# A change to a kernel

A Trainium2 kernel in Tile for eight cores. Each change is traced through the code before it is run; then its result is given, and at the end why.

## The inputs

From the reference program:

~~~python
kernel_name = 'mk_rec_standalone_d1_rec_r8_c9d8d2'
_drawn_inputs = setup_float32
def setup_float32(seed: int=0):
    np.random.seed(seed)
    _w = jnp.asarray
    def _rec_inputs():
        import jax
        import jax.numpy as jnp
        _rk = jax.random.key(0)
        r_x = -0.0002422 + 0.999987 * jax.random.normal(jax.random.fold_in(_rk, 1), (2048, 50, 32), jnp.float32)
        return r_x
    r_x = _rec_inputs()
    def _L0_rec_setup():
        import jax, jax.numpy as jnp
        import numpy as np
        B, N, D, T, HOPS = (2048, 50, 32, 2, 1)
        key = jax.random.key(0)
        ks = jax.random.split(key, 12)
        s = 0.05
        return {'x': jax.random.normal(ks[0], (B, N, D), jnp.float32), 'masker_param': jax.random.normal(ks[1], (T, N * D, N * N), jnp.float32) * s, 'masker_bias': jax.random.normal(ks[2], (T, N * N), jnp.float32) * s, 'weight': jax.random.normal(ks[3], (HOPS, D, D), jnp.float32) * s, 'w_ih': jax.random.normal(ks[4], (3 * D, D), jnp.float32) * s, 'w_hh': jax.random.normal(ks[5], (3 * D, D), jnp.float32) * s, 'b_ih': jax.random.normal(ks[6], (3 * D,), jnp.float32) * s, 'b_hh': jax.random.normal(ks[7], (3 * D,), jnp.float32) * s, 'bn_gamma': jnp.ones((T * N * D,), jnp.float32), 'bn_beta': jnp.zeros((T * N * D,), jnp.float32), 'ln_gamma': jnp.ones((T, N, D), jnp.float32), 'ln_beta': jnp.zeros((T, N, D), jnp.float32), 'attn_w': jax.random.normal(ks[8], (1, D), jnp.float32) * s, 'attn_b': jax.random.normal(ks[9], (1,), jnp.float32) * s}
    _L0_rec_all = _L0_rec_setup()
    _L0_rec_in = {k: v for k, v in _L0_rec_all.items() if k in ('masker_param', 'masker_bias', 'weight', 'w_ih', 'w_hh', 'b_ih', 'b_hh', 'bn_gamma', 'bn_beta', 'ln_gamma', 'ln_beta', 'attn_w', 'attn_b')}
    del _L0_rec_all
    return {'r_x': r_x, 'L0_rec_masker_param': _L0_rec_in['masker_param'], 'L0_rec_masker_bias': _L0_rec_in['masker_bias'], 'L0_rec_weight': _L0_rec_in['weight'], 'L0_rec_w_ih': _L0_rec_in['w_ih'], 'L0_rec_w_hh': _L0_rec_in['w_hh'], 'L0_rec_b_ih': _L0_rec_in['b_ih'], 'L0_rec_b_hh': _L0_rec_in['b_hh'], 'L0_rec_bn_gamma': _L0_rec_in['bn_gamma'], 'L0_rec_bn_beta': _L0_rec_in['bn_beta'], 'L0_rec_ln_gamma': _L0_rec_in['ln_gamma'], 'L0_rec_ln_beta': _L0_rec_in['ln_beta'], 'L0_rec_attn_w': _L0_rec_in['attn_w'], 'L0_rec_attn_b': _L0_rec_in['attn_b']}
def setup_float32(seed=0):
    import zlib
    import numpy as np
    out = dict(_drawn_inputs(seed))
    spreads = {'L0_rec_bn_gamma': (1.0, 0.2),
     'L0_rec_bn_beta': (0.0, 0.1),
     'L0_rec_ln_gamma': (1.0, 0.2),
     'L0_rec_ln_beta': (0.0, 0.1)}
    factors = {'L0_rec_masker_param': 4.958,
     'L0_rec_masker_bias': 8.0,
     'L0_rec_b_ih': 5.531,
     'L0_rec_b_hh': 5.806}
    for name, (base, spread) in spreads.items():
        noise = np.random.default_rng([zlib.crc32(name.encode()), seed]).standard_normal(out[name].shape)
        drawn = base * np.exp(spread * noise) if base else spread * noise
        out[name] = jnp.asarray(drawn.astype(out[name].dtype))
    for name, factor in factors.items():
        out[name] = (out[name] * factor).astype(out[name].dtype)
    return out
def setup_inputs():
    return {k: jnp.asarray(v).astype(jnp.bfloat16) for k, v in setup_float32(0).items()}
~~~

## The kernel

This version passes the check below.

~~~python
import numpy as np
import concourse.bass as bass
import concourse.tile as tile
from concourse import mybir
from concourse.masks import make_identity
F32 = mybir.dt.float32
BF = mybir.dt.bfloat16
AF = mybir.ActivationFunctionType
OP = mybir.AluOpType
AX = mybir.AxisListType
ET = mybir.EngineType
def input_shard_spec():
    return {"r_x": (("core_a", "core_b", "hbm"), None, None)}
def bcast(ap, axis, n):
    a = ap.unsqueeze(axis)
    shape = list(a.shape)
    shape[axis] = n
    return a.to_broadcast(shape)
def kernel(tc, ins, outs):
    nc = tc.nc
    with (
        tc.sbuf_pool(name="const", bufs=1) as cp,
        tc.sbuf_pool(name="wpool", bufs=3) as wpool,
        tc.sbuf_pool(name="work", bufs=3) as wk,
        tc.sbuf_pool(name="big", bufs=1) as bg,
        tc.psum_pool(name="psum", bufs=8) as pp,
        tc.manual_schedule(engines={ET.PE, ET.Pool, ET.Activation, ET.DVE}),
    ):
        body(nc, tc, ins, outs, cp, wpool, wk, bg, pp)
def body(nc, tc, ins, outs, cp, wpool, wk, bg, pp):
    out = outs[0]
    x = ins["r_x"]
    wp = ins["L0_rec_masker_param"]
    wb = ins["L0_rec_masker_bias"]
    NB, N, D, T = 256, 50, 32, 2
    ND = N * D
    NP = 25
    NL = 50
    GRP = [list(range(8))]
    PH = [(0, 20), (20, 40), (40, 50)]
    Y = bg.tile([128, 2, 2, 32, 50], BF, name="Y")
    Yf = Y[:].rearrange("p t h d n -> p (t h d n)")
    x_sb = Yf[:, 3200:6400].rearrange("p (h e) -> p h e", h=2)
    xr3 = x.rearrange("(p h) n d -> h p (n d)", h=2)
    nc.sync.dma_start(out=x_sb[:, 0, :], in_=xr3[0])
    wtiles = {}
    def load_w(Q, split=False):
        L0, L1 = 4 * Q, min(4 * Q + 4, NL)
        w = wpool.tile([128, 13, 400], BF, name="w")
        for t in range(T):
            a, b = max(L0, NP * t), min(L1, NP * t + NP)
            if a >= b:
                continue
            o = slice(100 * (a - L0), 100 * (b - L0))
            s = wp[t, :, 100 * (a - NP * t) : 100 * (b - NP * t)]
            nc.sync.dma_start(out=w[:, 0:6, o], in_=s[0:768, :].rearrange("(k p) f -> p k f", p=128))
            nc.sync.dma_start(out=w[:, 6:12, o], in_=s[768:1536, :].rearrange("(k p) f -> p k f", p=128))
            if split:
                nc.sync.dma_start(out=x_sb[:, 1, :], in_=xr3[1])
            nc.sync.dma_start(out=w[0:64, 12, o], in_=s[1536:1600, :])
            nc.sync.dma_start(
                out=w[64:65, 12, o], in_=wb[t : t + 1, 100 * (a - NP * t) : 100 * (b - NP * t)]
            )
        wtiles[Q] = w
    load_w(0, split=True)
    load_w(1)
    load_w(2)
    ident = cp.tile([128, 128], BF, name="ident")
    make_identity(nc, ident[:])
    wsm = cp.tile([96, 3, D], BF, name="wsm")
    nc.vector.memset(wsm[:], 0.0)
    nc.gpsimd.dma_start(out=wsm[0:96, 0, :], in_=ins["L0_rec_w_ih"][:, :])
    nc.gpsimd.dma_start(out=wsm[0:96, 1, :], in_=ins["L0_rec_w_hh"][:, :])
    nc.gpsimd.dma_start(out=wsm[0:32, 2, :], in_=ins["L0_rec_weight"][0, :, :])
    bb = cp.tile([3, 2, D], BF, name="bb")
    nc.gpsimd.dma_start(out=bb[:, 0, :], in_=ins["L0_rec_b_ih"].rearrange("(g d) -> g d", g=3))
    nc.gpsimd.dma_start(out=bb[:, 1, :], in_=ins["L0_rec_b_hh"].rearrange("(g d) -> g d", g=3))
    awr = cp.tile([1, 33], BF, name="awr")
    nc.gpsimd.dma_start(out=awr[:, 0:32], in_=ins["L0_rec_attn_w"][:, :])
    nc.gpsimd.dma_start(out=awr[:, 32:33], in_=ins["L0_rec_attn_b"].rearrange("(o d) -> o d", o=1))
    h_sb = bg.tile([128, NL, 128], BF, name="h_sb")
    nat = h_sb[0:50, 0:4, :].rearrange("p v (h e) -> p v h e", h=2)
    nc.gpsimd.dma_start(
        out=nat[:, 0, 0, :], in_=ins["L0_rec_bn_gamma"].rearrange("(l e) -> l e", e=64)
    )
    nc.gpsimd.dma_start(
        out=nat[:, 1, 0, :], in_=ins["L0_rec_bn_beta"].rearrange("(l e) -> l e", e=64)
    )
    lnp = [ins["L0_rec_ln_gamma"], ins["L0_rec_ln_beta"]]
    for k in range(2):
        nc.gpsimd.dma_start(
            out=nat[:, 2 + k, 0, :], in_=lnp[k].rearrange("t (p r) d -> (t p) (r d)", r=2)
        )
    xblk = bg.tile([128, 128, 2, 64], BF, name="xblk")
    xbz = xblk[:].rearrange("p b s e -> p (b s e)").bitcast(F32)
    nc.gpsimd.memset(xbz[:, 0:4096], 0.0)
    zero = cp.tile([128, 1], F32, name="zero")
    nc.vector.memset(zero[:], 0.0)
    nc.scalar.copy(xbz[:, 4096:8192].unsqueeze(1), bcast(zero[:], 2, 4096))
    CL = cp.tile([100, 2, 2, 2, 32], BF, name="CL")
    nc.vector.memset(CL[:], 0.0)
    onh = cp.tile([100, 2], BF, name="onh")
    xn = x.rearrange("(p h) n d -> h n p d", h=2)
    def load_xb(h, r):
        with nc.allow_non_contiguous_dma(reason="64 B rows of x"):
            nc.sync.dma_start(
                out=xblk[64 * r : 64 * r + 50, :, 1 - h, 32 * r : 32 * r + 32], in_=xn[h]
            )
    def load_cl():
        for k in range(2):
            for h in range(2):
                nc.sync.dma_start(
                    out=CL[50 * h : 50 * h + 50, :, h, k, :], in_=lnp[k].rearrange("t n d -> n t d")
                )
    load_xb(0, 0)
    adjb = []
    for s in range(3):
        a = bg.tile([128, 2, 8, 64], BF, name=f"adj{s}")
        nc.vector.memset(a[:, :, :, 50:64], 0.0)
        adjb.append(a)
    xT = bg.tile([128, 13, 2, 128], BF, name="xT")
    nc.vector.memset(xT[64:128, 12, :, :], 0.0)
    nc.vector.memset(xT[64:65, 12, :, :], 1.0)
    def x_trans(h):
        for g in range(0, 13, 4):
            n = min(4, 13 - g)
            pt = pp.tile([128, 8, 128], BF, name="ps")
            for s in range(n):
                kt = g + s
                w = 128 if kt < 12 else 64
                nc.tensor.transpose(pt[0:w, s, :], x_sb[:, h, kt * 128 : kt * 128 + w], ident[:])
            if g == 12:
                nc.vector.tensor_copy(xT[0:64, 12, h, :], pt[0:64, 0, :])
            else:
                nc.vector.tensor_copy(xT[:, g : g + n, h, :], pt[:, 0:n, :])
    def warm(n):
        pt = pp.tile([128, 8, 128], BF, name="ps")
        for s in range(n):
            nc.tensor.transpose(pt[:, s % 8, :], ident[:], ident[:])
    warm(22)
    x_trans(0)
    warm(18)
    adjT = bg.tile([128, NL, 2, 128], BF, name="adjT")
    GA = [bg.tile([128, NL, 128], BF, name=f"GA{i}") for i in range(2)]
    xG = bg.tile([128, 28, 128], BF, name="xG")
    def main(Q, h, mid=None):
        npr = min(4, NL - 4 * Q)
        nn, nw = 2 * npr, 100 * npr
        w = wtiles[Q]
        ps = pp.tile([128, 512], F32, name="ps")
        for kt in range(13):
            K = 128 if kt < 12 else 65
            nc.tensor.matmul(
                ps[:, 0:nw], lhsT=xT[0:K, kt, h, :], rhs=w[0:K, kt, 0:nw],
                start=(kt == 0), stop=(kt == 12),
            )
            if kt == 6 and mid is not None:
                mid()
        a = adjb[Q % 3]
        nc.scalar.activation(
            a[:, h, 0:nn, 0:50], ps[:, 0:nw].rearrange("p (n m) -> p n m", m=50), AF.Relu
        )
    def norm(Q, split=False):
        npr = min(4, NL - 4 * Q)
        nn = 2 * npr
        a = adjb[Q % 3]
        rs = wk.tile([128, 2, 8], F32, name="rs")
        for hs in ([slice(0, 1), slice(1, 2)] if split else [slice(0, 2)]):
            nc.vector.tensor_reduce(out=rs[:, hs, 0:nn], in_=a[:, hs, 0:nn, 0:50], axis=AX.X, op=OP.add)
            nc.vector.tensor_scalar(rs[:, hs, 0:nn], rs[:, hs, 0:nn], 1e-6, None, op0=OP.add)
            nc.vector.reciprocal(rs[:, hs, 0:nn], rs[:, hs, 0:nn])
            for h in range(hs.start, hs.stop):
                eng = nc.gpsimd if (not split and True) else nc.vector
                eng.tensor_tensor(
                    a[:, h, 0:nn, 0:50], a[:, h, 0:nn, 0:50], bcast(rs[:, h, 0:nn], 2, 50), op=OP.mult
                )
    def trans(Q):
        npr = min(4, NL - 4 * Q)
        a = adjb[Q % 3]
        pt = pp.tile([128, 8, 128], BF, name="ps")
        for s in range(npr):
            for h in range(2):
                nc.tensor.transpose(
                    pt[:, 2 * s + h, :], a[:, h, 2 * s : 2 * s + 2, :].rearrange("p a m -> p (a m)"),
                    ident[:],
                )
        nc.vector.tensor_copy(
            adjT[:, 4 * Q : 4 * Q + npr].rearrange("p l h b -> p (l h) b"), pt[:, 0 : 2 * npr, :]
        )
    def agg(ph, b0, nb):
        L0, L1 = PH[ph]
        n2 = 2 * (L1 - L0)
        ps = pp.tile([128, 512], F32, name="ps")
        for i in range(nb):
            nc.tensor.matmul(
                ps[:, i * n2 : i * n2 + n2],
                lhsT=xblk[:, b0 + i].rearrange("p s e -> p (s e)"),
                rhs=adjT[:, L0:L1, :, b0 + i], start=True, stop=True,
            )
        pv = ps[:, 0 : nb * n2].rearrange("p (b l h) -> p l h b", b=nb, h=2)
        nc.vector.tensor_copy(GA[1][0:64, L0:L1, b0 : b0 + nb], pv[0:64, :, 1, :])
        nc.scalar.copy(GA[0][64:128, L0:L1, b0 : b0 + nb], pv[64:128, :, 0, :])
    stt = [cp.tile([128, 2, b - a], F32, name=f"stt{i}") for i, (a, b) in enumerate(PH)]
    gst = {}
    bst = [cp.tile([128, b - a, 6], F32, name=f"bst{i}") for i, (a, b) in enumerate(PH)]
    def ginfo(Q):
        L0 = 4 * Q
        npr = min(4, NL - L0)
        ph = [i for i, (a, b) in enumerate(PH) if a <= L0 < b][0]
        p0 = L0 if L0 < 25 else L0 - 25
        return L0, L0 + npr, npr, npr * 128, ph, L0 - PH[ph][0], p0
    def gA(Q):
        L0, L1, npr, e, ph, lo, p0 = ginfo(Q)
        pg = [pp.tile([128, 512], F32, name="ps") for _ in range(3)]
        for g in (0, 2, 1):
            for s in range(2):
                nc.tensor.matmul(
                    pg[g][64 * s : 64 * s + 64, 0:e], lhsT=WS[:, s, g, :], rhs=GA[s][:, L0:L1, :],
                    start=True, stop=True,
                )
        r_ = wk.tile([128, 512], BF, name="r_")
        z_ = wk.tile([128, 512], BF, name="z_")
        p_ = wk.tile([128, 512], BF, name="p_")
        nc.scalar.activation(r_[:, 0:e], pg[0][:, 0:e], AF.Sigmoid, bias=bias[:, 0:1])
        nc.scalar.activation(p_[:, 0:e], pg[2][:, 0:e], AF.Identity, bias=bias[:, 2:3])
        nc.vector.tensor_mul(r_[:, 0:e], p_[:, 0:e], r_[:, 0:e])
        nc.scalar.activation(z_[:, 0:e], pg[1][:, 0:e], AF.Sigmoid, bias=bias[:, 1:2])
        gst[Q] = (r_, z_, p_)
    def gB(Q):
        L0, L1, npr, e, ph, lo, p0 = ginfo(Q)
        r_, z_, p_ = gst[Q]
        n_ = wk.tile([128, 512], BF, name="n_")
        xv = xG[:, p0 : p0 + npr, :].rearrange("p l b -> p (l b)")
        hv = h_sb[:, L0:L1, :].rearrange("p l b -> p (l b)")
        nc.scalar.activation(n_[:, 0:e], r_[:, 0:e], AF.Tanh)
        nc.vector.tensor_sub(p_[:, 0:e], xv, n_[:, 0:e])
        nc.vector.tensor_mul(p_[:, 0:e], z_[:, 0:e], p_[:, 0:e])
        nc.vector.tensor_add(hv, n_[:, 0:e], p_[:, 0:e])
        gst[Q] = n_
    def gC(Q):
        L0, L1, npr, e, ph, lo, p0 = ginfo(Q)
        d_ = gst[Q]
        if Q < 12:
            for j in range(npr):
                nc.vector.bn_stats(out=bst[ph][:, lo + j, :], in_=h_sb[:, L0 + j, :])
            return
        nc.vector.tensor_reduce(
            out=stt[ph][:, 0, lo : lo + npr], in_=h_sb[:, L0:L1, :], axis=AX.X, op=OP.add
        )
        for j in range(npr):
            nc.scalar.activation(
                d_[:, j * 128 : j * 128 + 128], h_sb[:, L0 + j, :], AF.Square,
                accum_out=stt[ph][:, 1, lo + j : lo + j + 1],
            )
    def fin(ph, lo=0, hi=None):
        hi = PH[ph][1] - PH[ph][0] if hi is None else hi
        n = hi - lo
        bv = bst[ph][:, lo:hi, :].rearrange("p l (e k) -> p (l e) k", e=2)
        tq = cp.tile([128, n, 2], F32, name=f"tq{ph}")
        tqv = tq[:].rearrange("p l e -> p (l e)")
        nc.vector.tensor_mul(tqv, bv[:, :, 1], bv[:, :, 1])
        nc.vector.tensor_tensor(stt[ph][:, 0, lo:hi], bst[ph][:, lo:hi, 1], bst[ph][:, lo:hi, 4], op=OP.add)
        nc.vector.scalar_tensor_tensor(tqv, in0=tqv, scalar=64.0, in1=bv[:, :, 2], op0=OP.mult, op1=OP.add)
        nc.vector.tensor_scalar_mul(stt[ph][:, 0, lo:hi], stt[ph][:, 0, lo:hi], 64.0)
        nc.vector.tensor_tensor(stt[ph][:, 1, lo:hi], tq[:, :, 0], tq[:, :, 1], op=OP.add)
    ab_ = {}
    mhalf = cp.tile([128, 20], F32, name="mhalf")
    nc.vector.memset(mhalf[:], -0.5)
    def bn_exchange(ph):
        nc2 = 2 * (PH[ph][1] - PH[ph][0])
        stall = cp.tile([128, 8, nc2], F32, name=f"stall{ph}")
        with tc.collective(replica_groups=GRP, shared_outs=[stall[:]], sems=1) as cc:
            (recv,) = cc.sems
            cc.remote_dma_broadcast_einops(
                stall[:], stt[ph][:].rearrange("p a b -> p (a b)"), remote_sem=recv,
                repeat="R p f -> S p R f",
            )
            cc.wait_inc(recv, 16, acquire=[stall[:]])
        ab_[ph] = stall
    def bn_coef(ph):
        L0, L1 = PH[ph]
        n = L1 - L0
        stall = ab_[ph]
        sg = cp.tile([128, 2 * n], F32, name=f"sg{ph}")
        nc.vector.tensor_reduce(
            out=sg[:], in_=stall[:].rearrange("p r f -> p f r"), axis=AX.X, op=OP.add
        )
        pf = pp.tile([128, 512], F32, name="ps")
        nc.tensor.matmul(pf[:, 0 : 2 * n], lhsT=Ff[:], rhs=sg[:], start=True, stop=True)
        mean = cp.tile([128, n], F32, name=f"mean{ph}")
        nc.vector.tensor_scalar_mul(mean[:], pf[:, 0:n], 1.0 / 2048)
        m2 = cp.tile([128, n], F32, name=f"m2{ph}")
        nc.vector.tensor_mul(m2[:], mean[:], mean[:])
        var = cp.tile([128, n], F32, name=f"var{ph}")
        nc.vector.scalar_tensor_tensor(
            var[:], in0=pf[:, n : 2 * n], scalar=1.0 / 2048, in1=m2[:], op0=OP.mult, op1=OP.subtract
        )
        nc.vector.tensor_scalar(var[:], var[:], 0.0, 1e-5, op0=OP.max, op1=OP.add)
        a_ = cp.tile([128, n], F32, name=f"a{ph}")
        nc.gpsimd.tensor_tensor(a_[:], var[:], mhalf[:, 0:n], op=OP.pow)
        ab_[ph] = (a_, mean)
    def bn_coef2(ph):
        L0, L1 = PH[ph]
        n = L1 - L0
        a_, mean = ab_[ph]
        nc.vector.tensor_mul(a_[:], a_[:], prm[:, 0, L0:L1])
        c_ = cp.tile([128, n], F32, name=f"c{ph}")
        nc.vector.tensor_mul(c_[:], a_[:], mean[:])
        nc.vector.tensor_sub(c_[:], prm[:, 1, L0:L1], c_[:])
        ab_[ph] = (a_, c_)
    S = cp.tile([128, NL, 8], F32, name="S")
    XE = ["p", "vavp", "vap"]
    def yprep(ph, lo, hi):
        L0 = PH[ph][0]
        a_, c_ = ab_[ph]
        for L in range(lo, hi):
            k = L - L0
            e = XE[ph][k % len(XE[ph])]
            if e == "a":
                nc.scalar.activation(
                    h_sb[:, L, :], h_sb[:, L, :], AF.Identity, scale=a_[:, k : k + 1], bias=c_[:, k : k + 1]
                )
            else:
                eng = nc.gpsimd if e == "p" else nc.vector
                eng.tensor_scalar(
                    h_sb[:, L, :], h_sb[:, L, :], a_[:, k : k + 1], c_[:, k : k + 1], op0=OP.mult, op1=OP.add
                )
        q_ = adjT[:, lo:hi, 0, :]
        if ph == 0:
            nc.gpsimd.tensor_mul(q_, h_sb[:, lo:hi, :], h_sb[:, lo:hi, :])
        else:
            nc.vector.tensor_mul(q_, h_sb[:, lo:hi, :], h_sb[:, lo:hi, :])
    def ystage(ph, lo, hi):
        n = hi - lo
        t, p0 = lo // 25, lo % 25
        q_ = adjT[:, lo:hi, 0, :]
        ps = pp.tile([128, 512], F32, name="ps")
        pv = ps[:, 0 : n * 136].rearrange("p (l e) -> p l e", e=136)
        for j in range(n):
            nc.tensor.matmul(pv[:, j, 0:134], lhsT=h_sb[:, lo + j, :], rhs=DG[:, lo + j, :], start=True, stop=True)
            nc.tensor.matmul(pv[:, j, 134:136], lhsT=q_[:, j, :], rhs=m2b[:], start=True, stop=True)
        nc.vector.tensor_copy(S[:, lo:hi, :], pv[:, :, 128:136])
        nc.scalar.copy(
            Y[:, t, :, :, 2 * p0 : 2 * p0 + 2 * n].rearrange("p h d (l r) -> p l (h d) r", r=2),
            pv[:, :, 0:128].rearrange("p l (e r) -> p l e r", r=2),
        )
    main(0, 0, mid=lambda: x_trans(1))
    main(0, 1)
    norm(0)
    identf = cp.tile([128, 128], F32, name="identf")
    nc.vector.tensor_copy(identf[:], ident[:])
    Ff = cp.tile([128, 128], F32, name="Ff")
    for h in range(2):
        nc.vector.tensor_add(Ff[:, 64 * h : 64 * h + 64], identf[:, 0:64], identf[:, 64:128])
    m4 = cp.tile([128, 4], F32, name="m4")
    nc.vector.tensor_reduce(
        out=m4[:], in_=ident[:].rearrange("p (q d) -> p q d", q=4), axis=AX.X, op=OP.add
    )
    on1 = cp.tile([100, 2], F32, name="on1")
    nc.vector.tensor_reduce(out=on1[:, 0:1], in_=ident[0:100, 0:50], axis=AX.X, op=OP.add)
    nc.vector.tensor_reduce(out=on1[:, 1:2], in_=ident[0:100, 50:100], axis=AX.X, op=OP.add)
    nc.vector.tensor_copy(onh[:], on1[:])
    m2b = cp.tile([128, 2], BF, name="m2b")
    nc.vector.tensor_copy(m2b[:, 0:1], m4[:, 0:1])
    nc.vector.tensor_add(m2b[:, 0:1], m4[:, 0:1], m4[:, 1:2])
    nc.vector.tensor_add(m2b[:, 1:2], m4[:, 2:3], m4[:, 3:4])
    ones_f = cp.tile([128, 128], BF, name="ones_f")
    nc.vector.memset(ones_f[:], 1.0)
    xg_s = Yf[:, 0:3200].rearrange("b (p h e) -> b p h e", p=25, h=2)
    nc.gpsimd.tensor_copy(
        xg_s.rearrange("b p h e -> b h p e"), x_sb.rearrange("b h (p e) -> b h p e", e=64)
    )
    main(1, 0)
    bsum = cp.tile([3, 4, D], F32, name="bsum")
    bs1 = cp.tile([3, D], F32, name="bs1")
    nc.vector.tensor_add(bs1[:], bb[:, 0, :], bb[:, 1, :])
    nc.vector.tensor_copy(bsum[:], bcast(bs1[:], 1, 4))
    awq = cp.tile([1, 4, D], BF, name="awq")
    nc.vector.tensor_copy(awq[:], bcast(awr[:, 0:32], 1, 4))
    natr = h_sb[0:50, 4:8, :].rearrange("p v (h e) -> p v h e", h=2)
    nc.vector.tensor_copy(natr, bcast(nat[:, :, 0, :], 2, 2))
    whr = cp.tile([96, 4, D], BF, name="whr")
    nc.vector.tensor_copy(whr[:], bcast(wsm[0:96, 1, :], 1, 4))
    pt = pp.tile([128, 8, 128], BF, name="ps")
    nc.tensor.transpose(pt[:, 0, 0:96], whr[:].rearrange("p r d -> p (r d)"), ident[0:96, 0:96])
    nc.tensor.transpose(pt[0:32, 1, 0:96], wsm[0:96, 0, :], ident[0:96, 0:96])
    nc.tensor.transpose(pt[0:32, 2, 0:32], wsm[0:32, 2, :], ident[0:32, 0:32])
    whh = cp.tile([128, 96], BF, name="whh")
    wihT = cp.tile([32, 96], BF, name="wihT")
    wT = cp.tile([32, 4, 32], BF, name="wT")
    nc.vector.tensor_copy(whh[:], pt[:, 0, 0:96])
    nc.vector.tensor_copy(wihT[:], pt[0:32, 1, 0:96])
    nc.vector.tensor_copy(wT[:], bcast(pt[0:32, 2, 0:32], 1, 4))
    main(1, 1)
    norm(1)
    pw = pp.tile([128, 512], F32, name="ps")
    nc.tensor.matmul(pw[:, 0:96], lhsT=wT[:].rearrange("p r d -> p (r d)"), rhs=wihT[:], start=True, stop=True)
    nc.tensor.matmul(
        pw[:, 96:99], lhsT=bsum[:].rearrange("p r d -> p (r d)"), rhs=identf[0:3, 0:3], start=True, stop=True
    )
    nc.tensor.matmul(
        pw[:, 99:100], lhsT=awq[:].rearrange("p r d -> p (r d)"), rhs=ones_f[0:1, 0:1], start=True, stop=True
    )
    nc.tensor.matmul(pw[:, 100:101], lhsT=ones_f[0:1, :], rhs=awr[:, 32:33], start=True, stop=True)
    wgi = cp.tile([128, 96], BF, name="wgi")
    nc.vector.tensor_copy(wgi[:], pw[:, 0:96])
    bias = cp.tile([128, 5], F32, name="bias")
    nc.vector.tensor_copy(bias[:], pw[:, 96:101])
    pt = pp.tile([128, 8, 128], BF, name="ps")
    for v in range(4):
        nc.tensor.transpose(pt[:, v, 0:50], natr[:, v].rearrange("p h e -> p (h e)"), ident[0:50, 0:50])
    prm = cp.tile([128, 4, 50], F32, name="prm")
    nc.vector.tensor_copy(prm[:], pt[:, 0:4, 0:50])
    WS = cp.tile([128, 2, 3, 64], BF, name="WS")
    nc.vector.memset(WS[:], 0.0)
    for s in range(2):
        for r in range(4):
            src = whh if (r < 2) == (s == 0) else wgi
            nc.gpsimd.tensor_copy(
                WS[32 * r : 32 * r + 32, s, :, 32 * (r % 2) : 32 * (r % 2) + 32],
                src[32 * r : 32 * r + 32, :].rearrange("p (g d) -> p g d", g=3),
            )
    load_w(3)
    load_xb(0, 1)
    trans(0)
    lga = cp.tile([128, 50], F32, name="lga")
    nc.vector.tensor_scalar_mul(lga[:], prm[:, 2, :], bias[:, 3:4])
    lba = cp.tile([128, 50], F32, name="lba")
    nc.vector.tensor_scalar_mul(lba[:], prm[:, 3, :], bias[:, 3:4])
    identp = cp.tile([128, 128], BF, name="identp")
    nc.gpsimd.tensor_copy(
        identp[:].rearrange("p (h d r) -> p h d r", h=2, r=2),
        ident[:].rearrange("p (h r d) -> p h d r", h=2, r=2),
    )
    DG = cp.tile([128, 50, 134], BF, name="DG")
    km = cp.tile([64, 2, 50, 2], BF, name="km")
    nc.vector.tensor_tensor(km[:, 0], bcast(lga[0:64, :], 2, 2), bcast(m4[0:64, 0:2], 1, 50), op=OP.mult)
    nc.vector.tensor_tensor(km[:, 1], bcast(lba[0:64, :], 2, 2), bcast(m4[0:64, 0:2], 1, 50), op=OP.mult)
    def xg_trans(g):
        n = min(8, 25 - g)
        pt = pp.tile([128, 8, 128], BF, name="ps")
        for s in range(n):
            nc.tensor.transpose(pt[:, s, :], xg_s[:, g + s].rearrange("b h e -> b (h e)"), ident[:])
        nc.scalar.copy(xG[:, g : g + n, :], pt[:, 0:n, :])
    main(2, 0)
    xg_trans(0)
    xg_trans(8)
    main(2, 1)
    norm(2)
    load_w(4)
    load_xb(1, 0)
    xg_trans(16)
    xg_trans(24)
    trans(1)
    nc.gpsimd.tensor_copy(xG[:, 25:28, :], xG[:, 0:3, :])
    def ga_copy(s, t):
        o = slice(64 * s, 64 * s + 64)
        nc.gpsimd.tensor_copy(GA[s][o, 25 * t : 25 * t + 25, :], xG[o, 0:25, :])
    dgl = list(range(0, 50, 10))
    def dg_piece():
        if dgl:
            l = dgl.pop(0)
            nc.gpsimd.tensor_tensor(
                DG[:, l : l + 10, 0:128], bcast(identp[:], 1, 10), bcast(prm[:, 2, l : l + 10], 2, 128), op=OP.mult
            )
    ga_copy(0, 0)
    main(3, 0)
    pk = pp.tile([128, 512], F32, name="ps")
    nc.tensor.matmul(
        pk[:, 0:200], lhsT=ones_f[0:64, :], rhs=km[:].rearrange("p k l r -> p (k l r)"), start=True, stop=True
    )
    k2 = cp.tile([128, 2, 50], F32, name="k2")
    k3 = cp.tile([128, 2, 50], F32, name="k3")
    nc.vector.tensor_copy(k2[:].rearrange("p t n -> p (t n)"), pk[:, 0:100])
    nc.vector.tensor_scalar(k3[:].rearrange("p t n -> p (t n)"), pk[:, 100:200], bias[:, 4:5], None, op0=OP.add)
    main(3, 1)
    norm(3)
    ga_copy(1, 0)
    load_w(5)
    load_xb(1, 1)
    trans(2)
    nc.vector.tensor_tensor(
        DG[:, :, 128:132], bcast(lga[:], 2, 4), bcast(m4[:], 1, 50), op=OP.mult
    )
    nc.vector.tensor_copy(DG[:, :, 132:134], bcast(m2b[:], 1, 50))
    main(4, 0)
    main(4, 1)
    norm(4)
    dg_piece()
    load_w(6)
    load_cl()
    trans(3)
    side = []
    def run_side(n):
        for _ in range(n):
            if side:
                side.pop(0)()
    def agg_jobs(ph, nb):
        return [lambda b0=b0: agg(ph, b0, min(nb, 128 - b0)) for b0 in range(0, 128, nb)]
    def step(Q, per):
        main(Q, 0)
        run_side(per)
        main(Q, 1)
        norm(Q, split=(Q == 12))
        if Q + 2 < 13:
            load_w(Q + 2)
        trans(Q - 1)
        run_side(per)
    def flush():
        while side:
            side.pop(0)()
    def y_jobs(ph):
        lo, hi = PH[ph]
        cuts = [(l, min(l + 3, e)) for b, e in ((lo, min(hi, 25)), (max(lo, 25), hi)) for l in range(b, e, 3)]
        prep = [lambda a=a, b=b: yprep(ph, a, b) for a, b in cuts]
        post = [lambda a=a, b=b: ystage(ph, a, b) for a, b in cuts]
        return prep, post
    def run(jobs):
        for j in jobs:
            j()
    pr0, po0 = y_jobs(0)
    pr1, po1 = y_jobs(1)
    pr2, po2 = y_jobs(2)
    def exe(jobs):
        for j in jobs:
            if isinstance(j, list):
                run(j)
            elif isinstance(j, tuple):
                j[0](*j[1:])
            else:
                j()
    def half(Q, h, *jobs, mid=None):
        main(Q, h, mid=None if mid is None else lambda: exe(mid))
        if h == 1:
            norm(Q, split=(Q == 12))
            if Q + 2 < 13:
                load_w(Q + 2)
        exe(jobs)
    half(5, 0)
    half(5, 1, (trans, 4), dg_piece)
    aj = agg_jobs(0, 12)
    half(6, 0, aj[3:6], mid=aj[0:3])
    half(6, 1, (trans, 5), aj[9:], dg_piece, mid=aj[6:9])
    half(7, 0, (gA, 0))
    half(7, 1, (trans, 6), (gB, 0), (gA, 1), dg_piece)
    half(8, 0, (gB, 1), (gC, 0), (gA, 2))
    half(8, 1, (trans, 7), (gB, 2), (gC, 1), (ga_copy, 0, 1), mid=[(gA, 3)])
    half(9, 0, (gB, 3), (gC, 2), (gA, 4), dg_piece)
    half(9, 1, (trans, 8), (gB, 4), (gC, 3), (gC, 4), (fin, 0), (bn_exchange, 0), (ga_copy, 1, 1))
    half(10, 0)
    aj = agg_jobs(1, 12)
    half(10, 1, (trans, 9))
    half(11, 0, aj[3:6], mid=[aj[0:3], (bn_coef, 0)])
    half(11, 1, (bn_coef2, 0), aj[9:], (trans, 10), pr0[0:3], mid=aj[6:9])
    half(12, 0, (gB, 5), (gA, 6), mid=[(gA, 5)])
    half(12, 1, pr0[3:], (gA, 7))
    trans(11)
    gB(6)
    gC(5)
    gA(8)
    trans(12)
    gB(7)
    aj = agg_jobs(2, 24)
    gA(9)
    run(aj[0:2])
    gC(6)
    gB(8)
    run(aj[2:4])
    gC(7)
    gB(9)
    run(aj[4:])
    gC(8)
    gA(10)
    gC(9)
    gA(11)
    gB(10)
    fin(1)
    bn_exchange(1)
    gA(12)
    run(po0[0:3])
    gB(11)
    gC(10)
    gB(12)
    gC(11)
    gC(12)
    fin(2, 0, 8)
    bn_exchange(2)
    run(po0[3:])
    bn_coef(1)
    bn_coef2(1)
    run(pr1[0:4])
    bn_coef(2)
    run(po1[0:2])
    run(pr1[4:])
    run(po1[2:])
    bn_coef2(2)
    run(pr2)
    run(po2)
    warm(30)
    s12 = cp.tile([128, 2, 2], F32, name="s12")
    nc.vector.tensor_reduce(
        out=s12[:].rearrange("p k h -> p (k h)"), in_=S[:, :, 4:8].rearrange("p l k -> p k l"), axis=AX.X, op=OP.add
    )
    nlmu = cp.tile([128, 2], F32, name="nlmu")
    nc.vector.tensor_scalar_mul(nlmu[:], s12[:, 0, :], -1.0 / (T * ND))
    lm2 = cp.tile([128, 2], F32, name="lm2")
    nc.vector.tensor_mul(lm2[:], nlmu[:], nlmu[:])
    lvar = cp.tile([128, 2], F32, name="lvar")
    nc.vector.scalar_tensor_tensor(
        lvar[:], in0=s12[:, 1, :], scalar=1.0 / (T * ND), in1=lm2[:], op0=OP.mult, op1=OP.subtract
    )
    nc.vector.tensor_scalar(lvar[:], lvar[:], 0.0, 1e-5, op0=OP.max, op1=OP.add)
    lrs = cp.tile([128, 2], F32, name="lrs")
    nc.gpsimd.tensor_tensor(lrs[:], lvar[:], mhalf[:, 0:2], op=OP.pow)
    sc = cp.tile([128, 2, 2, 50], F32, name="sc")
    for h in range(2):
        nc.vector.scalar_tensor_tensor(
            sc[:, :, h, :].rearrange("p t (l r) -> p t l r", r=2),
            in0=k2[:].rearrange("p t (l r) -> p t l r", r=2), scalar=nlmu[:, h : h + 1],
            in1=S[:, :, 2 * h : 2 * h + 2].rearrange("p (t l) r -> p t l r", t=2), op0=OP.mult, op1=OP.add,
        )
    for h in range(2):
        nc.vector.scalar_tensor_tensor(
            sc[:, :, h, :], in0=sc[:, :, h, :], scalar=lrs[:, h : h + 1], in1=k3[:], op0=OP.mult, op1=OP.add
        )
    mx = cp.tile([128, 2, 2], F32, name="mx")
    nc.vector.tensor_reduce(out=mx[:], in_=sc[:], axis=AX.X, op=OP.max)
    nc.vector.tensor_tensor(sc[:], sc[:], bcast(mx[:], 3, 50), op=OP.subtract)
    ew = cp.tile([128, 2, 2, 50], BF, name="ew")
    nc.scalar.activation(ew[:], sc[:], AF.Exp)
    acc = pp.tile([128, 512], F32, name="ps")
    pt = pp.tile([128, 8, 128], BF, name="ps")
    for t in range(T):
        nc.tensor.transpose(pt[0:100, t, :], ew[:, t].rearrange("p h n -> p (h n)"), ident[:])
    eT = cp.tile([100, 2, 128], BF, name="eT")
    nc.scalar.copy(eT[:], pt[0:100, 0:2, :])
    pb = pp.tile([128, 512], F32, name="ps")
    for t in range(T):
        nc.tensor.matmul(
            pb[:, 128 * t : 128 * t + 128], lhsT=eT[:, t, :],
            rhs=CL[:, t].rearrange("p h k d -> p (h k d)"), start=True, stop=True,
        )
        nc.tensor.matmul(pb[:, 256 + 2 * t : 258 + 2 * t], lhsT=eT[:, t, :], rhs=onh[:], start=True, stop=True)
    pbs = cp.tile([128, 260], F32, name="pbs")
    nc.scalar.copy(pbs[:], pb[:, 0:260])
    fin_ = {}
    def rsm_block():
        rsm = cp.tile([128, 2, 2], F32, name="rsm")
        nc.vector.reciprocal(rsm[:].rearrange("p t h -> p (t h)"), pbs[:, 256:260])
        kk = cp.tile([128, 2, 2], F32, name="kk")
        nc.gpsimd.tensor_tensor(kk[:], rsm[:], bcast(lrs[:], 1, 2), op=OP.mult)
        nk = cp.tile([128, 2, 2], F32, name="nk")
        nc.gpsimd.tensor_tensor(nk[:], kk[:], bcast(nlmu[:], 1, 2), op=OP.mult)
        pbv = pbs[:, 0:256].rearrange("p (g k d) -> p g k d", k=2, d=32)
        f1 = cp.tile([128, 2, 2, 32], F32, name="f1")
        f1v = f1[:].rearrange("p t h d -> p (t h) d")
        f2 = cp.tile([128, 4, 32], F32, name="f2")
        nc.gpsimd.tensor_tensor(
            f1v, pbv[:, :, 0, :], bcast(nk[:].rearrange("p t h -> p (t h)"), 2, 32), op=OP.mult
        )
        nc.gpsimd.tensor_tensor(
            f2[:], pbv[:, :, 1, :], bcast(rsm[:].rearrange("p t h -> p (t h)"), 2, 32), op=OP.mult
        )
        nc.gpsimd.tensor_tensor(f1v, f1v, f2[:], op=OP.add)
        fin_["kk"], fin_["f1"] = kk, f1
    n0 = 0
    for pc in (14, 14, 12, 10):
        yv = Y[:, :, :, :, n0 : n0 + pc].rearrange("p t h d n -> p (t h) d n")
        ev = ew[:, :, :, n0 : n0 + pc].rearrange("p t h n -> p (t h) n")
        nc.vector.tensor_tensor(yv, yv, bcast(ev, 2, 32), op=OP.mult)
        for n in range(n0, n0 + pc):
            nc.tensor.matmul(
                acc[:, 0:128], lhsT=ident[:], rhs=Y[:, :, :, :, n].rearrange("p t h d -> p (t h d)"),
                start=(n == 0), stop=(n == 49),
            )
        n0 += pc
        if n0 == 28:
            rsm_block()
    kk, f1 = fin_["kk"], fin_["f1"]
    f3 = cp.tile([128, 4, 32], F32, name="f3")
    nc.vector.tensor_tensor(
        f3[:], acc[:, 0:128].rearrange("p (g d) -> p g d", d=32),
        bcast(kk[:].rearrange("p t h -> p (t h)"), 2, 32), op=OP.mult,
    )
    fo = cp.tile([128, 2, 2, 32], BF, name="fo")
    nc.vector.tensor_tensor(
        fo[:].rearrange("p h t d -> p t h d"), f3[:].rearrange("p (t h) d -> p t h d", t=2), f1[:], op=OP.add
    )
    oall = cp.tile([128, 8, 128], BF, name="oall")
    with tc.collective(replica_groups=GRP, shared_outs=[oall[:]], sems=1) as cc:
        (recv,) = cc.sems
        cc.remote_dma_broadcast_einops(
            oall[:], fo[:].rearrange("p h t d -> p (h t d)"), remote_sem=recv,
            repeat="R p f -> S p R f",
        )
        cc.wait_inc(recv, 16, acquire=[oall[:]])
    nc.sync.dma_start(
        out=out.rearrange("(r p h) f -> p r h f", r=8, h=2),
        in_=oall[:].rearrange("p r (h f) -> p r h f", h=2),
    )
~~~

## The check

Each version is built for the chip and then run in the instruction-level simulator with its race detector on. The run must end, and the outputs must be finite and agree with the reference within bounds. A version can fail by a data race, a semaphore race, a deadlock, NaN or inf, wrong values, a read of memory that it has not written, or a refusal by the build. The simulator fills memory that was never written with NaN and refuses most reads of bytes that still belong to an earlier tile. Tile gives a tile its slot at its first write; tiles of one tag take their slots in the order in which the code first writes them, while other ready work may be reordered; a deadlock over slots is found when the kernel is built.

## Change 1, to the kernel above

~~~diff
--- before.py
+++ after.py
@@ -37,7 +37,7 @@
     NP = 25
     NL = 50
     GRP = [list(range(8))]
-    PH = [(0, 20), (20, 40), (40, 50)]
+    PH = [(0, 20), (20, 36), (36, 50)]
     Y = bg.tile([128, 2, 2, 32, 50], BF, name="Y")
     Yf = Y[:].rearrange("p t h d n -> p (t h d n)")
     x_sb = Yf[:, 3200:6400].rearrange("p (h e) -> p h e", h=2)
@@ -143,7 +143,7 @@
     adjT = bg.tile([128, NL, 2, 128], BF, name="adjT")
     GA = [bg.tile([128, NL, 128], BF, name=f"GA{i}") for i in range(2)]
     xG = bg.tile([128, 28, 128], BF, name="xG")
-    def main(Q, h, mid=None):
+    def main(Q, h, mid=None, midk=6):
         npr = min(4, NL - 4 * Q)
         nn, nw = 2 * npr, 100 * npr
         w = wtiles[Q]
@@ -154,7 +154,7 @@
                 ps[:, 0:nw], lhsT=xT[0:K, kt, h, :], rhs=w[0:K, kt, 0:nw],
                 start=(kt == 0), stop=(kt == 12),
             )
-            if kt == 6 and mid is not None:
+            if kt == midk and mid is not None:
                 mid()
         a = adjb[Q % 3]
         nc.scalar.activation(
@@ -187,7 +187,7 @@
         nc.vector.tensor_copy(
             adjT[:, 4 * Q : 4 * Q + npr].rearrange("p l h b -> p (l h) b"), pt[:, 0 : 2 * npr, :]
         )
-    def agg(ph, b0, nb):
+    def agg(ph, b0, nb, eng="b"):
         L0, L1 = PH[ph]
         n2 = 2 * (L1 - L0)
         ps = pp.tile([128, 512], F32, name="ps")
@@ -198,8 +198,10 @@
                 rhs=adjT[:, L0:L1, :, b0 + i], start=True, stop=True,
             )
         pv = ps[:, 0 : nb * n2].rearrange("p (b l h) -> p l h b", b=nb, h=2)
-        nc.vector.tensor_copy(GA[1][0:64, L0:L1, b0 : b0 + nb], pv[0:64, :, 1, :])
-        nc.scalar.copy(GA[0][64:128, L0:L1, b0 : b0 + nb], pv[64:128, :, 0, :])
+        e1 = nc.scalar.copy if eng == "a" else nc.vector.tensor_copy
+        e0 = nc.vector.tensor_copy if eng == "v" else nc.scalar.copy
+        e1(GA[1][0:64, L0:L1, b0 : b0 + nb], pv[0:64, :, 1, :])
+        e0(GA[0][64:128, L0:L1, b0 : b0 + nb], pv[64:128, :, 0, :])
     stt = [cp.tile([128, 2, b - a], F32, name=f"stt{i}") for i, (a, b) in enumerate(PH)]
     gst = {}
     bst = [cp.tile([128, b - a, 6], F32, name=f"bst{i}") for i, (a, b) in enumerate(PH)]
@@ -297,7 +299,11 @@
         )
         nc.vector.tensor_scalar(var[:], var[:], 0.0, 1e-5, op0=OP.max, op1=OP.add)
         a_ = cp.tile([128, n], F32, name=f"a{ph}")
-        nc.gpsimd.tensor_tensor(a_[:], var[:], mhalf[:, 0:n], op=OP.pow)
+        if ph == 2:
+            nc.scalar.activation(var[:], var[:], AF.Sqrt)
+            nc.vector.reciprocal(a_[:], var[:])
+        else:
+            nc.gpsimd.tensor_tensor(a_[:], var[:], mhalf[:, 0:n], op=OP.pow)
         ab_[ph] = (a_, mean)
     def bn_coef2(ph):
         L0, L1 = PH[ph]
@@ -309,7 +315,7 @@
         nc.vector.tensor_sub(c_[:], prm[:, 1, L0:L1], c_[:])
         ab_[ph] = (a_, c_)
     S = cp.tile([128, NL, 8], F32, name="S")
-    XE = ["p", "vavp", "vap"]
+    XE = ["pa", "vap", "vap"]
     def yprep(ph, lo, hi):
         L0 = PH[ph][0]
         a_, c_ = ab_[ph]
@@ -344,7 +350,7 @@
             Y[:, t, :, :, 2 * p0 : 2 * p0 + 2 * n].rearrange("p h d (l r) -> p l (h d) r", r=2),
             pv[:, :, 0:128].rearrange("p l (e r) -> p l e r", r=2),
         )
-    main(0, 0, mid=lambda: x_trans(1))
+    main(0, 0, mid=lambda: x_trans(1), midk=10)
     main(0, 1)
     norm(0)
     identf = cp.tile([128, 128], F32, name="identf")
@@ -381,17 +387,18 @@
     nc.vector.tensor_copy(natr, bcast(nat[:, :, 0, :], 2, 2))
     whr = cp.tile([96, 4, D], BF, name="whr")
     nc.vector.tensor_copy(whr[:], bcast(wsm[0:96, 1, :], 1, 4))
-    pt = pp.tile([128, 8, 128], BF, name="ps")
-    nc.tensor.transpose(pt[:, 0, 0:96], whr[:].rearrange("p r d -> p (r d)"), ident[0:96, 0:96])
-    nc.tensor.transpose(pt[0:32, 1, 0:96], wsm[0:96, 0, :], ident[0:96, 0:96])
-    nc.tensor.transpose(pt[0:32, 2, 0:32], wsm[0:32, 2, :], ident[0:32, 0:32])
     whh = cp.tile([128, 96], BF, name="whh")
     wihT = cp.tile([32, 96], BF, name="wihT")
     wT = cp.tile([32, 4, 32], BF, name="wT")
-    nc.vector.tensor_copy(whh[:], pt[:, 0, 0:96])
-    nc.vector.tensor_copy(wihT[:], pt[0:32, 1, 0:96])
-    nc.vector.tensor_copy(wT[:], bcast(pt[0:32, 2, 0:32], 1, 4))
-    main(1, 1)
+    def prep_t():
+        pt = pp.tile([128, 8, 128], BF, name="ps")
+        nc.tensor.transpose(pt[:, 0, 0:96], whr[:].rearrange("p r d -> p (r d)"), ident[0:96, 0:96])
+        nc.tensor.transpose(pt[0:32, 1, 0:96], wsm[0:96, 0, :], ident[0:96, 0:96])
+        nc.tensor.transpose(pt[0:32, 2, 0:32], wsm[0:32, 2, :], ident[0:32, 0:32])
+        nc.vector.tensor_copy(whh[:], pt[:, 0, 0:96])
+        nc.vector.tensor_copy(wihT[:], pt[0:32, 1, 0:96])
+        nc.vector.tensor_copy(wT[:], bcast(pt[0:32, 2, 0:32], 1, 4))
+    main(1, 1, mid=prep_t, midk=8)
     norm(1)
     pw = pp.tile([128, 512], F32, name="ps")
     nc.tensor.matmul(pw[:, 0:96], lhsT=wT[:].rearrange("p r d -> p (r d)"), rhs=wihT[:], start=True, stop=True)
@@ -495,8 +502,11 @@
         for _ in range(n):
             if side:
                 side.pop(0)()
-    def agg_jobs(ph, nb):
-        return [lambda b0=b0: agg(ph, b0, min(nb, 128 - b0)) for b0 in range(0, 128, nb)]
+    def agg_jobs(ph, nb, engs="b"):
+        return [
+            lambda b0=b0, e=engs[i % len(engs)]: agg(ph, b0, min(nb, 128 - b0), e)
+            for i, b0 in enumerate(range(0, 128, nb))
+        ]
     def step(Q, per):
         main(Q, 0)
         run_side(per)
@@ -536,67 +546,57 @@
             if Q + 2 < 13:
                 load_w(Q + 2)
         exe(jobs)
-    half(5, 0)
-    half(5, 1, (trans, 4), dg_piece)
     aj = agg_jobs(0, 12)
-    half(6, 0, aj[3:6], mid=aj[0:3])
-    half(6, 1, (trans, 5), aj[9:], dg_piece, mid=aj[6:9])
-    half(7, 0, (gA, 0))
-    half(7, 1, (trans, 6), (gB, 0), (gA, 1), dg_piece)
-    half(8, 0, (gB, 1), (gC, 0), (gA, 2))
-    half(8, 1, (trans, 7), (gB, 2), (gC, 1), (ga_copy, 0, 1), mid=[(gA, 3)])
-    half(9, 0, (gB, 3), (gC, 2), (gA, 4), dg_piece)
-    half(9, 1, (trans, 8), (gB, 4), (gC, 3), (gC, 4), (fin, 0), (bn_exchange, 0), (ga_copy, 1, 1))
-    half(10, 0)
-    aj = agg_jobs(1, 12)
-    half(10, 1, (trans, 9))
-    half(11, 0, aj[3:6], mid=[aj[0:3], (bn_coef, 0)])
-    half(11, 1, (bn_coef2, 0), aj[9:], (trans, 10), pr0[0:3], mid=aj[6:9])
-    half(12, 0, (gB, 5), (gA, 6), mid=[(gA, 5)])
-    half(12, 1, pr0[3:], (gA, 7))
+    half(5, 0, dg_piece)
+    half(5, 1, aj[0:3], dg_piece, mid=[(trans, 4)])
+    half(6, 0, aj[6:9], dg_piece, mid=aj[3:6])
+    half(6, 1, (gA, 0), mid=[aj[9:], (trans, 5)])
+    half(7, 0, (gB, 0), (gA, 1))
+    half(7, 1, (gB, 1), (gC, 0), (gA, 2), mid=[(trans, 6)])
+    half(8, 0, (gB, 2), (gC, 1), (gA, 3), (ga_copy, 0, 1))
+    half(8, 1, (gB, 3), (gC, 2), (gA, 4), mid=[(trans, 7)])
+    half(9, 0, (gB, 4), (gC, 3), (gC, 4), (fin, 0), (bn_exchange, 0), (ga_copy, 1, 1))
+    half(9, 1, mid=[(trans, 8)])
+    aj = agg_jobs(1, 16)
+    half(10, 0, aj[3:6], (bn_coef, 0), mid=aj[0:3])
+    half(10, 1, (gA, 5), mid=[aj[6:], (trans, 9)])
+    half(11, 0, (bn_coef2, 0), (gB, 5), (gA, 6), pr0[0:2])
+    half(11, 1, (gB, 6), (gC, 5), (gA, 7), pr0[2:3], mid=[(trans, 10)])
+    half(12, 0, (gB, 7), (gC, 6), (gA, 8), pr0[3:5], po0[0:2])
+    half(12, 1, (gB, 8), (gC, 7), pr0[5:], po0[2:4])
     trans(11)
-    gB(6)
-    gC(5)
-    gA(8)
     trans(12)
-    gB(7)
-    aj = agg_jobs(2, 24)
+    aj = agg_jobs(2, 16, "ava")
+    run(aj[0:4])
+    gC(8)
+    run(aj[4:])
+    fin(1)
+    bn_exchange(1)
     gA(9)
-    run(aj[0:2])
-    gC(6)
-    gB(8)
-    run(aj[2:4])
-    gC(7)
+    gA(10)
     gB(9)
-    run(aj[4:])
-    gC(8)
-    gA(10)
     gC(9)
     gA(11)
     gB(10)
-    fin(1)
-    bn_exchange(1)
+    gC(10)
     gA(12)
-    run(po0[0:3])
+    bn_coef(1)
     gB(11)
-    gC(10)
+    gC(11)
     gB(12)
-    gC(11)
     gC(12)
-    fin(2, 0, 8)
+    fin(2, 0, 12)
     bn_exchange(2)
-    run(po0[3:])
-    bn_coef(1)
     bn_coef2(1)
-    run(pr1[0:4])
+    run(po0[4:])
+    run(pr1)
+    run(po1)
+    warm(30)
     bn_coef(2)
-    run(po1[0:2])
-    run(pr1[4:])
-    run(po1[2:])
     bn_coef2(2)
     run(pr2)
     run(po2)
-    warm(30)
+    warm(20)
     s12 = cp.tile([128, 2, 2], F32, name="s12")
     nc.vector.tensor_reduce(
         out=s12[:].rearrange("p k h -> p (k h)"), in_=S[:, :, 4:8].rearrange("p l k -> p k l"), axis=AX.X, op=OP.add
~~~

### Trace

1. The hunks in order.
 - `PH` becomes (0,20), (20,36), (36,50). This resizes `stt`, `bst`, `tq`, `stall`, `sg`, `mean`, `m2`, `var`, `a`, `c`, and the agg and y cuts.
 - `main` gains `midk`, the trip at which `mid` runs.
 - `agg` gains `eng`, which picks the evacuating engine for a "ps" bank into `GA[1][0:64]` and `GA[0][64:128]`.
 - `bn_coef` for ph 2 uses `AF.Sqrt` and `nc.vector.reciprocal` in place of the Pool `pow`.
 - `XE` redistributes the `yprep` engines.
 - `main(0, 0, ...)` takes midk=10.
 - `prep_t` wraps one "ps" tile and moves into `main(1, 1)` at trip 8.
 - `agg_jobs` cycles `engs`.
 - The tail schedule is rewritten: `aj`, `trans`, `gA`/`gB`/`gC`, `fin`, `bn_exchange`, `dg_piece`, `pr*`/`po*`, `warm`.

2. Phase shapes. Does every quad fall in one phase? Q=5..8 cover L 20..36 (ph 1), Q=9 starts at L0=36 with ph=2 and lo=0, and Q=12 has L0=48, npr=2, lo=12. `fin(2, 0, 12)` covers the twelve bn_stats columns of Q=9..11, and Q=12 writes `stt[2][:, :, 12:14]` directly. `fin(1)` takes n=16, filled by gC(5)..gC(8). `mhalf[:, 0:n]` needs at most 20 columns and has 20. All columns are covered.

3. PSUM widths in `agg`. ph 0: n2=40, nb=12 gives 480, last job nb=8 gives 320. ph 1: n2=32, nb=16 gives 512, exactly one 2 KiB bank. ph 2: n2=28, nb=16 gives 448. Each matmul writes its own columns with start and stop set and nothing accumulates over it. The Trainium skill states that one matmul output must fit one bank of 512 fp32 values; 512 is inside that.

4. Engine legality of the new operands. In `agg`, eng "a" runs two ScalarE copies and "v" two VectorE copies; both engines may read PSUM, and the destination is SBUF BF. `nc.scalar.activation(var[:], var[:], AF.Sqrt)` reads `var` after `op0=OP.max, op1=OP.add`, so its input is at least 1e-5, and the reciprocal then gives the same quantity as the -0.5 power. GpSimd is not handed any PSUM operand. Legal.

5. `prep_t`. Are its inputs written before trip 8 of `main(1, 1)`? `nc.vector.tensor_copy(whr[:], ...)` precedes it in the code, and `wsm` is loaded at the start. `whh`, `wihT` and `wT` are allocated before and written inside; their first readers are the `pw` matmul and the `WS` copies, both after `main(1, 1, mid=prep_t, midk=8)`. Held slots are main's ps plus one, of eight. No cycle there.

6. Slots with `mid` running inside `main`. Among the heaviest of the halves is half(10,1): main's ps, aj[6:] with two agg tiles, and trans(9) with one. Each of those is evacuated by DVE or ACT instructions issued directly behind it, not behind main's Relu. half(6,0) has three aggs in `mid`, at most four open with main's. For `wk` with bufs=3, gA(9), gA(10), gB(9), gA(11), gB(10), gA(12) leaves at most two quads whose r_, z_, p_ are still awaiting gB. Space for every one.

7. trans and agg inputs. trans(4) is the mid of half(5,1), reading `adjb[1]`, normalised by norm(4) earlier, while main(5) fills `adjb[2]`. aj[0:3] of ph 0 follows, needing adjT 0..20 from trans 0..4. trans(5) to trans(8) come before aj of ph 1 in half(10,0); trans(8) runs in half(9,1). For ph 2, trans(9) to trans(12) precede `run(aj[0:4])`. All ph 0 jobs run: 3+3+3+2=11. Ordered by Tile on the same tiles.

8. gA inputs. gA(0) comes in half(6,1) after aj[9:]. gA(5) follows aj[6:] of ph 1 in half(10,1). gA(6) covers L 24..28 and needs ga_copy(·,1): (0,1) is in half(8,0) and (1,1) in half(9,0). gA(9) follows both ph 2 runs. Each gB follows its gA, and each gC its gB.

9. y cuts. ph 0 has seven jobs: pr0[0:2], [2:3], [3:5], [5:] cover them, and po0[0:2], [2:4], [4:] likewise. ph 1 has six, ph 2 has five: (36,39), (39,42), (42,45), (45,48), (48,50). po0[0:2] in half(12,0) follows pr0[0:5]. `Y` overlays `x_sb` and `xg_s`, whose last reads are `x_trans(1)` and `xg_trans(24)`, long before. Clean.

10. Who writes `DG` before `ystage` reads it? Columns 128:134 are written for all fifty L after trans(2). Columns 0:128 come only from `dg_piece`, where `dgl = list(range(0, 50, 10))` holds five entries, and each call pops one and writes `DG[:, l : l + 10, 0:128]`. The old code calls it after norm(4), and in half(5,1), half(6,1), half(7,1) and half(9,0): five calls. Is the count kept?

11. New calls: the unchanged `dg_piece()` after norm(4) pops 0; `half(5, 0, dg_piece)` pops 10; `half(5, 1, aj[0:3], dg_piece, ...)` pops 20; `half(6, 0, aj[6:9], dg_piece, ...)` pops 30. half(6,1) through half(12,1), and every later line, contain no further call, and no `mid` list carries one. Entry 40 stays in `dgl`.

12. Consequence. `DG` is one `cp` tile, and `DG[:, 40:50, 0:128]` has no writer at all. `ystage(2, 39, 42)`, the second job of `run(po2)`, issues at j=1 `rhs=DG[:, lo + j, :]` with L=40, reading 134 columns of which 128 are unwritten. L=41 to 49 do the same. It would spread NaN into `pv[:, j, 0:128]` and `Y` if read through.

13. Remaining places. `bn_exchange(1)` and `bn_exchange(2)` each have their own `stall{ph}` and recv semaphore, and each precedes its `bn_coef`. `bn_coef2(1)` follows `bn_coef(1)`. `XE` strings only move work among engines writing distinct L rows of `h_sb`. The sizes over phases sum as before (tq: 20+16+12=48 against 20+20+8=48).

14. Weighing. The PSUM slots, shapes and orderings close in steps 2 to 9. The fifth `dg_piece` is dropped, so a read of never-written SBUF at L=40 is certain on every schedule. It should be met at that matmul as an unwritten read, ahead of NaN in the output. The forecast is a failure by a read of unwritten memory.

Verdict before the run: it reads memory that it has not written, or goes out of bounds (chance of passing: 3 in 100).

### Result

The version read memory that it had not written, or went out of bounds.

~~~text
concourse.bass_interp.WorkerFailure: Worker process crashed during simulation: 1 (exit code 1), 2 (exit code 1), 3 (exit code 1), 4 (exit code 1), 5 (exit code 1), 6 (exit code 1), 7 (exit code 1), 8 (exit code 1)
Worker 1 raised RuntimeError: Attempt to read data for sbuf tensor DG_422 (id: 58) accessed memory that's partially uninitialized
(The other workers' errors are in this exception's `raised`, and on stderr.)
~~~

## Trying a fix

Steps 10 to 12 found this fault. The message's `DG_422` is the tile `DG`; "partially uninitialized" matches its `[:, 40:50, 0:128]` without a writer. The rewritten schedule keeps four of five `dg_piece` calls. A repair must run the fifth before `run(po2)`; the end of `half(6, 1, ...)` restores it where an old call stood.

~~~diff
--- before.py
+++ after.py
@@ -551,5 +551,5 @@
     half(5, 1, aj[0:3], dg_piece, mid=[(trans, 4)])
     half(6, 0, aj[6:9], dg_piece, mid=aj[3:6])
-    half(6, 1, (gA, 0), mid=[aj[9:], (trans, 5)])
+    half(6, 1, (gA, 0), dg_piece, mid=[aj[9:], (trans, 5)])
     half(7, 0, (gB, 0), (gA, 1))
     half(7, 1, (gB, 1), (gC, 0), (gA, 2), mid=[(trans, 6)])
~~~

Five calls now pop 0, 10, 20, 30 and 40, so columns 0:128 of all fifty rows of `DG` are written before the first `ystage`. The call adds one Pool instruction, no tile and no PSUM slot, and its inputs `identp` and `prm` are ready long before. What remains is a fault hidden in the new tail, such as the `Sqrt` path or the exchange order; the phase shapes, slot counts and job lists recount cleanly, so a pass is expected. Chance of passing: 90 in 100.

The patched version passed the check.

With the fifth `dg_piece` back and nothing else altered, the check finds no fault. The run did not locate the read, and the patched version was not run on a chip. The patch cures the fault: `DG[:, 40:50, 0:128]` gets its data. It gives up no part of the change. Any later slot before `run(po2)`, such as the end of `half(7, 1, ...)`, would do too.

## Why change 1 failed

The rule is the check's own: no read of memory that the version has not written. Before the change, five calls of `dg_piece` matched the five entries of `dgl`, the last in `half(9, 0)`, ahead of every `ystage`. Nothing in the code tests that `dgl` ends empty. On a chip the result would be unreliable too (not run): by the code, leftover bytes would feed the products for ten of the fifty rows and reach `Y` and the output.

The trace in hindsight. The forecast was right. Steps 10 to 12 decided it. The results confirm the tensor and the missing call; the reading instruction, the L=40 matmul in the second job of `po2`, remains likely.

Step 9 is false in one clause: "whose last reads are `x_trans(1)` and `xg_trans(24)`". The last read of `x_sb` is the later `nc.gpsimd.tensor_copy` into `xg_s`, which stands after `main(0, 1)`; `xg_trans(24)` is right for `xg_s`. Both reads still precede every `ystage`, so the finding is unaffected. The trace named no second fault, and the patched version shows that none of the step 2 to 9 doubts fails the check.

To carry over. When a schedule rewrite moves calls that each pop one piece from a list, count the calls against the list's entries, and check that the last piece is written before the first read of its rows.
